# Flamingo-style block: gated attention, mixture of experts, quantised feed-forward

A Trainium2 kernel in raw Bass, and a series of changes to it. Each change is traced through the code, then its result is given.

The kernel runs as stages, each with its own semaphores and one instruction stream per engine. `stage_norm` lets DVE normalise 128-row tiles with ACT's square root, then PE transposes them and ACT and DVE split the result into a high and a low part. `stage_attention` loops over head groups i and four query blocks u of 512: PE computes scores into two PSUM slots, ACT applies Exp, and PE multiplies the probabilities by the values. Beside the scores PE and DVE find the row maxima two blocks ahead with `max_step`, and at block `NEXT_AT` = 2 PE, ACT and DVE project keys and queries of the next group into `kn_hi`, `kmask` and `qdiag`. SP lays operands by DMA, and counting semaphores such as `proj_read`, `next_ready`, `max_used` and `q_laid` order the engines.

## The inputs

The reference program's inputs, by name, type and shape:

~~~text
x: float32 [1, 2048, 256]
ctx_1024: float32 [1, 1601, 256]
mask_BxS2_bk0: bool [1, 1601]
g_xattn: float32 [2]
g_ffn: float32 [2]
L0_xattn_g1: float32 [256]
L0_xattn_b1: float32 [256]
L0_xattn_g2: float32 [256]
L0_xattn_b2: float32 [256]
L0_xattn_Wq: float32 [256, 1024]
L0_xattn_Wkv: float32 [256, 2048]
L0_xattn_Wout: float32 [1024, 256]
L0_ffn_router_w: float32 [256, 8]
L0_ffn_router_b: float32 [8]
L0_ffn_W1: float32 [8, 256, 128]
L0_ffn_b1: float32 [8, 128]
L0_ffn_W2: float32 [8, 128, 256]
L0_ffn_b2: float32 [8, 256]
L1_xattn_Wq: float32 [256, 256]
L1_xattn_bq: float32 [256]
L1_xattn_Wk: float32 [256, 256]
L1_xattn_bk: float32 [256]
L1_xattn_Wv: float32 [256, 256]
L1_xattn_bv: float32 [256]
L1_xattn_Wo: float32 [256, 256]
L1_xattn_bo: float32 [256]
L1_ffn_w_gate: float32 [1024, 256]
L1_ffn_w_up: float32 [1024, 256]
L1_ffn_w_down: float32 [256, 1024]
~~~

## The kernel

This version passes the check below. Parts that the changes do not touch are left out, as marked.

~~~python
import concourse.bass as bass
from concourse import mybir
from contextlib import ExitStack
FP32 = mybir.dt.float32
FP16 = mybir.dt.float16
BF16 = mybir.dt.bfloat16
ALU = mybir.AluOpType
ACT = mybir.ActivationFunctionType
AX = mybir.AxisListType
P = 128
D = 256
DC = D // P
TOK = 2048
NX = TOK // P
CTX = 1601
NCT = -(-CTX // P)
CTXP = NCT * P
CTX_LAST = CTX - (NCT - 1) * P
QB = 512
NU = TOK // QB
HALF = P // 2
EPS = 1e-5
WSCALE = 16.0
MASKED = -1e30
RY = 3
AHEAD = 2
NEXT_AT = NU - AHEAD
LATE = 5
NE, EF = 8, 128
FF = 1024
ROUND = 1.5 * 2.0 ** 23
def wait(eng, sem, value):
    if not isinstance(value, int) or value > 0:
        eng.wait_ge(sem, value)
def split_even(n, parts):
    return [(j + 1) * n // parts - j * n // parts for j in range(parts)]
class Semaphores:
    def __init__(self, nc, tag):
        self.nc, self.tag, self.all = nc, tag, []
    def __call__(self, name):
        self.all.append(self.nc.alloc_semaphore(f"{self.tag}_{name}"))
# ... lines 42 to 50 left out
def allocate(nc, ctx):
    m = Memory()
    def sb(name, shape, dt=FP32):
        return ctx.enter_context(nc.sbuf_tensor(name, shape, dt))
# ... lines 55 to 61 left out
    m.slot = [ctx.enter_context(nc.psum_tensor(f"slot{n}", [P, 1024], FP32)) for n in range(2)]
    m.bank = [ctx.enter_context(nc.psum_tensor(f"bank{n}", [P, 512], FP32)) for n in range(2)]
    m.wide = ctx.enter_context(nc.psum_tensor("wide", [P, 1024], FP32))
    return m
def stage_setup(nc, m, x_in, gates_in):
    with Semaphores(nc, "setup") as sem, ExitStack() as ctx:
        gates = ctx.enter_context(nc.sbuf_tensor("gates_raw", [P, 4], FP32))
# ... lines 69 to 73 left out
        def _(sp):
            sp.dma_start(gates[:, :], gates_in[0:1, :].broadcast_to([P, 4])).then_inc(gates_sem, 16)
            sp.dma_start(m.x[:, :, :], x_in.rearrange("(t p) d -> p t d", p=P)).then_inc(x_in_sem, 16)
            sp.wait_ge(x_in_sem, 16)
        @block.gpsimd
        def _(pool):
            nc.gpsimd.memset(m.ident[:, :], 0.0).then_inc(zeroed, 1)
            pool.wait_ge(zeroed, 1)
            nc.gpsimd.affine_select(out=m.ident[:, :], in_=m.ident[:, :], compare_op=ALU.not_equal, fill=1.0,
                                    base=0, pattern=[[-1, P]], channel_multiplier=1)
        @block.scalar
        def _(act):
            act.wait_ge(gates_sem, 16)
            nc.scalar.activation(m.tg[:, :], gates[:, :], ACT.Tanh)
def stage_norm(nc, m, tag, src, nt, hi=None, lo=None, norms=1, affine=None, load=None, rows=None):
    groups = [list(range(a, min(a + 4, nt))) for a in range(0, nt, 4)] if rows is None else []
    with Semaphores(nc, tag) as sem, ExitStack() as ctx:
        def sb(name, shape, dt=FP32):
            return ctx.enter_context(nc.sbuf_tensor(f"{tag}_{name}", shape, dt))
        stats = sb("stats", [P, nt, 6])
        mv = sb("mv", [P, nt, 2])
        std = sb("std", [P, nt])
        rstd = sb("rstd", [P, nt])
        eps = sb("eps", [P, 1])
        xn = sb("xn", [P, nt, D]) if rows is None else rows
        y = sb("y", [P, 2, 512])
        gb = sb("gb", [P, 2, DC])
        loaded, gb_loaded = sem("loaded"), sem("gb_loaded")
        padded, eps_set, stats_done = sem("padded"), sem("eps_set"), sem("stats_done")
        aggregated, std_done, rstd_done, normed = sem("aggregated"), sem("std_done"), sem("rstd_done"), sem("normed")
        turned, y_ready, hi_done, lo_done = sem("turned"), sem("y_ready"), sem("hi_done"), sem("lo_done")
        block = ctx.enter_context(nc.Block())
        n_load = 0
        if load is not None:
            n_load = 1 + (CTX_LAST < P)
        @block.sync
        def _(sp):
            if load is not None:
                full = (nt - 1) * P
                sp.dma_start(src[:, 0:nt - 1, :], load[0:full, :].rearrange("(t p) d -> p t d", p=P)).then_inc(loaded, 16)
                sp.wait_ge(padded, 1)
                sp.dma_start(src[0:CTX_LAST, nt - 1, :], load[full:full + CTX_LAST, :]).then_inc(loaded, 16)
            if affine is not None:
                sp.dma_start(gb[:, :, :], affine).then_inc(gb_loaded, 16)
        @block.vector
        def _(dve):
            nc.vector.memset(eps[:, :], EPS).then_inc(eps_set, 1)
            if load is not None:
                nc.vector.memset(src[:, nt - 1, :], 0.0).then_inc(padded, 1)
                dve.wait_ge(loaded, 16 * n_load)
            for r in range(norms):
                a = src if r == 0 else xn
                if r:
                    dve.wait_ge(normed, nt * r)
                for t in range(nt):
                    nc.vector.bn_stats(stats[:, t, :], a[:, t, :]).then_inc(stats_done, 1)
                for t in range(nt):
                    dve.wait_ge(stats_done, r * nt + t + 1)
                    nc.vector.bn_aggr(mv[:, t, :], stats[:, t, :]).then_inc(aggregated, 1)
                dve.wait_ge(std_done, r + 1)
                nc.vector.reciprocal(rstd[:, :], std[:, :]).then_inc(rstd_done, 1)
                dve.wait_ge(rstd_done, r + 1)
                dve.wait_ge(aggregated, (r + 1) * nt)
                for t in range(nt):
                    nc.vector.tensor_scalar(xn[:, t, :], a[:, t, :], mv[:, t, 0:1], rstd[:, t:t + 1],
                                            ALU.subtract, ALU.mult).then_inc(normed, 1)
            for g, tiles in enumerate(groups):
                w = len(tiles) * P
                for c in range(DC):
                    n = g * DC + c
                    dve.wait_ge(hi_done, n + 1)
                    nc.vector.tensor_tensor(lo[:, c, g * 512:g * 512 + w], y[:, n % 2, 0:w],
                                            hi[:, c, g * 512:g * 512 + w], ALU.subtract).then_inc(lo_done, 1)
        @block.scalar
        def _(act):
            act.wait_ge(eps_set, 1)
            for r in range(norms):
                act.wait_ge(aggregated, (r + 1) * nt)
                nc.scalar.activation(std[:, :], mv[:, :, 1], ACT.Sqrt, bias=eps[:, 0:1]).then_inc(std_done, 1)
            if affine is not None:
                act.wait_ge(gb_loaded, 16)
            for g, tiles in enumerate(groups):
                w = len(tiles) * P
                for c in range(DC):
                    n = g * DC + c
                    act.wait_ge(turned, n + 1)
                    if n >= 2:
                        act.wait_ge(lo_done, n - 1)
                    if affine is None:
                        nc.scalar.activation(y[:, n % 2, 0:w], m.slot[n % 2][:, 0:w], ACT.Copy).then_inc(y_ready, 1)
                    else:
                        nc.scalar.activation(y[:, n % 2, 0:w], m.slot[n % 2][:, 0:w], ACT.Identity,
                                             bias=gb[:, 1, c:c + 1], scale=gb[:, 0, c:c + 1]).then_inc(y_ready, 1)
                    act.wait_ge(y_ready, n + 1)
                    nc.scalar.activation(hi[:, c, g * 512:g * 512 + w], y[:, n % 2, 0:w], ACT.Copy).then_inc(hi_done, 1)
        @block.tensor
        def _(pe):
            for g, tiles in enumerate(groups):
                pe.wait_ge(normed, (norms - 1) * nt + tiles[-1] + 1)
                for c in range(DC):
                    n = g * DC + c
                    if n >= 2:
                        pe.wait_ge(y_ready, n - 1)
                    for j, t in enumerate(tiles):
                        last = nc.tensor.transpose(m.slot[n % 2][:, j * P:(j + 1) * P], xn[:, t, c * P:(c + 1) * P],
                                                   m.ident[:, :])
                    last.then_inc(turned, 1)
class Attention:
    def __init__(self, name, latents, head, heads, q_scale, biased, gate):
# ... lines 183 to 193 left out
        self.nl = NX if latents else 0
        self.nt = self.nl + NCT
        self.keys = self.nt * P
        self.kchunks = [(a, 512, True) for a in range(0, self.nl * P, 512)]
        self.kchunks += [(self.nl * P + a, min(512, CTXP - a), False) for a in range(0, CTXP, 512)]
        self.vgroups = [list(range(a, min(a + 4, self.nt))) for a in range(0, self.nt, 4)]
        self.qblock = P // heads
        self.nblock = QB // self.qblock
        self.mchunks = [(a, 512, False) for a in range(0, self.nl * P, 512)]
        self.mchunks += [(a, CTXP // 4, True) for a in range(0, CTXP, CTXP // 4)]
        self.msteps = len(self.mchunks) * self.nblock
        n = 4 if latents else 2
        self.kparts = [(j * self.nt // n, (j + 1) * self.nt // n) for j in range(n)]
        self.pool_tiles = [t for t in range(self.nt) if t * 20 // 29 != (t + 1) * 20 // 29] if not self.stacked else []
        self.dve_tiles = [t for t in range(self.nt) if t not in self.pool_tiles] if not self.stacked else []
        if self.stacked:
            self.raw_at, self.den_after, self.att_at, self.out_after = 3, 4, 10, 14
        else:
            self.raw_at, self.den_after, self.att_at, self.out_after = 2, 4, 10, 13
        self.turn_after, self.res_at = 7, self.out_after + 2
def stage_attention(nc, m, a, w_in, wo_in, mask_in, bv_in=None, bo_in=None):
    NT, NL, KEYS = a.nt, a.nl, a.keys
    NK, NV = len(a.kchunks), len(a.vgroups)
    NKQ = NK + NU
    MS = a.msteps
    G, PITCH, QW, NB, RP = a.heads, a.pitch, a.qblock, a.nblock, a.ring
    PAIRS = G // 2
    NS = NT * PAIRS
    STEPS, TILES = NU * NS, NU * NT
    n_pass = 1 if a.stacked else 2
    with Semaphores(nc, a.name) as sem, ExitStack() as ctx:
        def sb(name, shape, dt=FP32):
            return ctx.enter_context(nc.sbuf_tensor(f"{a.name}_{name}", shape, dt))
# ... lines 227 to 257 left out
        mcol_u8 = sb("mcol_u8", [P, NCT], mybir.dt.uint8)
        mbias = sb("mask_bias", [P, NT])
        if a.biased:
            qk_bias, bscale = sb("qk_bias", [P, 2]), sb("bias_scale", [P, 2])
            bv = sb("bv", [P, a.groups, P])
            bo = sb("bo", [P, D])
            bos = sb("bo_gated", [P, D])
        w_loaded, w_split, wo_loaded = sem("w_loaded"), sem("w_split"), sem("wo_loaded")
        split16, wscale_set = sem("w_scaled"), sem("wscale_set")
        mask_loaded, bias_loaded = sem("mask_loaded"), sem("bias_loaded")
        zeros_set, prep = sem("zeros_set"), sem("prep")
        proj_done, proj_read = sem("proj_done"), sem("proj_read")
        y_used, hi_ready = sem("y_used"), sem("hi_ready")
        next_ready, kmask_part = sem("next_ready"), sem("kmask_part")
        k_laid = [sem(f"k_laid{c}") for c in range(len(a.kparts))]
        q_laid = [sem(f"q_laid{u}") for u in range(NU)]
        scores_ready, probs_ready, av_done = sem("scores_ready"), sem("probs_ready"), sem("av_done")
        added_v, added_p = sem("added_v"), sem("added_p")
        raw_ready = sem("raw_ready")
        den_ready, inverted = sem("den_ready"), sem("inverted")
# ... lines 278 to 282 left out
        block = ctx.enter_context(nc.Block())
        def summed(tiles, i, u, n):
            return (i * NU + u) * (len(tiles) - 1) + n + 1
        def place(i, u):
            return i * NU + u + 1
        wide = [m.wide[:, n * 512:(n + 1) * 512] for n in range(2)]
        slots = []
        for u in range(NU):
            for t in range(NS):
                slots.append(("scores", u, t))
                if t == a.out_after:
                    slots.append(("out", u, 0))
        room = []
        for u in range(NU):
            rooms = [(t, z) for t in range(LATE * PAIRS if u == NEXT_AT else 0, NS) for z in range(3)
                     if z < 2 or t % PAIRS == PAIRS - 1]
            room.append(dict(zip(rooms, split_even(MS, len(rooms)))))
        places = [[sum(r.get((t, z), 0) for z in range(3)) for t in range(NS)] for r in room]
        def bank_of(n):
            return m.slot[(n // 2) % 2][:, (n % 2) * 512:(n % 2) * 512 + 512]
        def consumed(k, i):
            kind, u, t = slots[k]
            if kind == "scores":
                return probs_ready, i * STEPS + u * NS + t + 1
            return gated_ready, place(i, u)
        def ahead(i, u):
            return i * NU + u + AHEAD
        def groups_before(it):
            return it * NKQ + (it - 1) * NV if not isinstance(it, int) or it else 0
# ... lines 312 to 314 left out
        def _(sp):
            sp.dma_start(w_st[:, :], w_in[0, :, :]).then_inc(w_loaded, 16)
            sp.dma_start(valid_u8[:, :], mask_in[0][0:1, :].broadcast_to([P, CTXP])).then_inc(mask_loaded, 16)
            sp.dma_start(mcol_u8[:, :], mask_in[1]).then_inc(mask_loaded, 16)
            if a.biased:
                sp.dma_start(bv[:, :, :].rearrange("p n c -> p (n c)"), bv_in[0:1, :].broadcast_to([P, a.groups * P])).then_inc(bias_loaded, 16)
                sp.dma_start(bo[:, :], bo_in[0:1, :].broadcast_to([P, D])).then_inc(bias_loaded, 16)
            sp.wait_ge(zeros_set, 1)
            def lay_q(u, i):
                wait(sp, scores_ready, i * STEPS + (u + 1) * NS if i is not None else 0)
                c = slice(u * QB, (u + 1) * QB)
                for h in range(G):
# ... lines 327 to 334 left out
                    for dst, src in parts:
                        sp.dma_start(dst, src).then_inc(q_laid[u], 16)
            def lay_shift(i, u):
                sp.wait_ge(shift_ready, i * NU + u + 1)
                for h in range(G):
                    dst = q_op[h][-1][HALF:HALF + 1, u * QB:(u + 1) * QB].rearrange("o (j q) -> o j q", q=QW)
                    sp.dma_start(dst, shift[:, h * QW:(h + 1) * QW]).then_inc(shift_laid, 16)
            def lay_k(n, i):
                lo, hi = a.kparts[n]
                wait(sp, scores_ready, i * STEPS + (NU - 1) * NS + hi * PAIRS if i is not None else 0)
                c = slice(lo * P, hi * P)
                for h in range(G):
# ... lines 347 to 354 left out
                    for dst, src in parts:
                        sp.dma_start(dst, src).then_inc(k_laid[n], 16)
            def group(i, last=False):
                if not last:
                    sp.wait_ge(w_split, i + 2)
                    sp.wait_ge(zeros_set, 1)
                    sp.dma_start(w_st[:, :], w_in[i + 2, :, :]).then_inc(w_loaded, 16)
                lay_shift(i, 1)
                sp.wait_ge(out_ready, place(i, 0))
                sp.wait_ge(zeros_set, 1)
                sp.dma_start(wo[:, :], wo_in[i, :, :]).then_inc(wo_loaded, 16)
                lay_shift(i, 2)
                if last:
                    lay_shift(i, 3)
                    return
                sp.wait_ge(next_ready, i + 2)
                lay_q(0, i)
                lay_q(1, i)
                lay_shift(i, 3)
                lay_q(2, i)
                lay_k(0, i)
                lay_shift(i + 1, 0)
                for n in range(1, len(a.kparts)):
                    lay_k(n, i)
                lay_q(3, i)
            sp.wait_ge(w_split, 1)
            sp.dma_start(w_st[:, :], w_in[1, :, :]).then_inc(w_loaded, 16)
            sp.wait_ge(next_ready, 1)
            for n in range(len(a.kparts)):
                lay_k(n, None)
# ... lines 385 to 391 left out
        def _(pool):
# ... lines 393 to 411 left out
            def add(i, u, t):
# ... lines 413 to 423 left out
                nc.gpsimd.tensor_tensor(acc_p[:, u % 2, :], before, prob[:, k % RP, :], ALU.add).then_inc(added_p, 1)
            def group(i, last=False):
                for u in range(NU):
                    for t in range(NS):
                        if u == NU - 1 and t == 0 and not last:
                            pool.wait_ge(proj_read, groups_before(i + 2))
                            split(i + 2)
                        if t == a.att_at:
                            divide(i, u)
                        if t == a.res_at:
                            residual(i, u)
                        if t in a.pool_tiles:
                            add(i, u, t)
# ... lines 437 to 451 left out
        def _(act):
            def project_values(it):
                g0, y0 = groups_before(it), y_before(it)
                for n, tiles in enumerate(a.vgroups):
# ... lines 456 to 458 left out
                    if a.biased:
                        act.wait_ge(y_used, y0 + n - RY + 1)
                        nc.scalar.activation(y[:, n % RY, 0:w], src, ACT.Copy, scale=1.0 / WSCALE).then_inc(proj_read, 1)
                    else:
                        dst = val[:, tiles[0]:tiles[-1] + 1, :].rearrange("p t c -> p (t c)")
                        nc.scalar.activation(dst, src, ACT.Copy, scale=1.0 / WSCALE).then_inc(proj_read, 1)
            def project_next(it, n0):
                g0, y0, yn = groups_before(it), y_before(it), n0 if a.biased else 0
                for j in range(NKQ):
                    n, b = n0 + j, (yn + j) % RY
                    w = a.kchunks[j][1] if j < NK else QB
                    act.wait_ge(proj_done, g0 + n + 1)
                    wait(act, y_used, y0 + yn + j - RY + 1)
                    src = bank_of(n)[:, 0:w]
                    scale = (1.0 if j < NK else a.q_scale) / WSCALE
                    if a.biased:
                        bias = qk_bias[:, 1:2] if j < NK else qk_bias[:, 0:1]
                        nc.scalar.activation(y[:, b, 0:w], src, ACT.Identity, bias=bias, scale=scale).then_inc(proj_read, 1)
                    else:
                        nc.scalar.activation(y[:, b, 0:w], src, ACT.Copy, scale=scale).then_inc(proj_read, 1)
            def take_raw(i, u):
                act.wait_ge(av_done, (i * NU + u) * NT + 1)
                nc.scalar.activation(att[:, :], m.bank[(u - 1) % 2][:, :], ACT.Copy).then_inc(raw_ready, 1)
            def gate_outputs(i, u, slot):
                act.wait_ge(out_ready, place(i, u))
                nc.scalar.activation(gated[:, :], m.slot[slot][:, :], ACT.Copy, scale=m.tg[:, a.gate:a.gate + 1]).then_inc(gated_ready, 1)
            def group(i, last=False):
                project_values(i + 1)
                if not a.stacked:
                    act.wait_ge(added_p, summed(a.pool_tiles, i, 0, 0))
                    act.wait_ge(added_v, summed(a.dve_tiles, i, 0, 0))
                for u in range(NU):
                    if u == NEXT_AT and not last:
                        project_next(i + 1, NV)
                    for t in range(NS):
                        k = u * NS + t
                        if t == a.raw_at:
                            take_raw(i, u)
                        if t == a.out_after + 1:
                            gate_outputs(i, u, slots.index(("out", u, 0)) % 2)
                        act.wait_ge(scores_ready, i * STEPS + k + 1)
                        if k >= RP:
                            o = (k - RP) // PAIRS
                            act.wait_ge(av_done, i * TILES + o + 2)
                            for tiles, added in ((a.pool_tiles, added_p), (a.dve_tiles, added_v)):
                                if o % NT in tiles:
                                    act.wait_ge(added, summed(tiles, i, o // NT, max(tiles.index(o % NT), 1)))
                        slot = slots.index(("scores", u, t))
                        nc.scalar.activation(prob[:, k % RP, :], m.slot[slot % 2][:, :], ACT.Exp,
                                             bias=mbias[:, t // PAIRS:t // PAIRS + 1]).then_inc(probs_ready, 1)
            act.wait_ge(prep, 1)
            project_next(0, 0)
            with act.Fori(0, a.groups - 1) as i:
                group(i)
            group(a.groups - 1, last=True)
            take_raw(a.groups, 0)
            gate_outputs(a.groups, 0, 0)
        @block.vector
        def _(dve):
            chain = [0]
            link_sem = sem("dve_chain")
            def link(ins):
                chain[0] += 1
                ins.then_inc(link_sem, 1)
                dve.wait_ge(link_sem, chain[0])
            nc.vector.memset(mbias[:, :], 0.0)
            nc.vector.memset(qdiag[:, :, :, :], 0.0)
            nc.vector.memset(wo[:, :], 0.0)
            nc.vector.memset(m.bank[1][:, :], 1.0)
            if not a.stacked:
                nc.vector.memset(ones[:, :], 1.0)
                nc.vector.memset(acc_v[:, 1, :], 1.0)
                nc.vector.memset(acc_p[:, 1, :], 1.0)
            if a.stacked:
                row = m.ident[:, :].rearrange("p (g c) -> p g c", c=PITCH)[:, :, PITCH // 2:PITCH // 2 + 1]
                nc.vector.tensor_copy(spread[:, :].rearrange("p (g c) -> p g c", c=PITCH), row.broadcast_to([P, G, PITCH]))
            for h in range(G):
                for op, v in ((k_op, 1.0), (q_op, 0.0)):
                    t = op[h][-1]
                    lo = 0 if a.stacked else HALF
                    link(nc.vector.memset(t[lo:P, :], 0.0))
                    link(nc.vector.memset(t[HALF:HALF + 1, :], v))
            nc.vector.memset(rden[:, :], 0.0).then_inc(zeros_set, 1)
            dve.wait_ge(mask_loaded, 32)
            nc.vector.tensor_copy(valid[:, :], valid_u8[:, :])
            link(nc.vector.tensor_scalar(mbias[:, NL:NT], mcol_u8[:, :], -1.0, -MASKED, ALU.add, ALU.mult))
            if a.biased:
                dve.wait_ge(bias_loaded, 32)
                ones_cols = bv[:, :, :].rearrange("p n (h c) -> p (n h) c", c=PITCH)[:, :, PITCH // 2:]
                link(nc.vector.memset(ones_cols, 1.0))
                link(nc.vector.tensor_scalar(bos[:, :], bo[:, :], m.tg[:, a.gate:a.gate + 1], None, ALU.mult))
                for t in range(NX):
                    ins = nc.vector.tensor_tensor(m.x[:, t, :], m.x[:, t, :], bos[:, :], ALU.add)
                link(ins)
            nc.vector.memset(rden[:, 0:1], 0.0).then_inc(prep, 1)
            nc.vector.memset(rden[:, 1:2], 0.0).then_inc(av_done, 1)
            nc.vector.memset(rden[:, 2:3], 0.0).then_inc(added_p, 1)
            nc.vector.memset(rden[:, 3:4], 0.0).then_inc(added_v, 1)
            nc.vector.memset(rden[:, 4:5], 0.0).then_inc(res_added, 1)
            def project_values(it, group):
                g0 = groups_before(it)
                for n, tiles in enumerate(a.vgroups if a.biased else []):
                    w = len(tiles)
                    dve.wait_ge(proj_read, g0 + n + 1)
                    row = bv[:, group:group + 1, :] if isinstance(group, int) else bv[:, bass.ds(group, 1), :]
                    nc.vector.tensor_tensor(val[:, tiles[0]:tiles[-1] + 1, :],
                                            y[:, n % RY, 0:w * P].rearrange("p (t c) -> p t c", c=P),
                                            row.broadcast_to([P, w, P]), ALU.add).then_inc(y_used, 1)
            def project_next(it, n0):
                g0, yn = groups_before(it), n0 if a.biased else 0
                for c in range(len(a.kparts)):
                    wait(dve, k_laid[c], it * 16 * 3 * G)
                for j in range(NKQ):
                    key = j < NK
                    if not key:
                        wait(dve, q_laid[j - NK], it * 16 * 3 * G)
                    c0, w = a.kchunks[j][:2] if key else ((j - NK) * QB, QB)
                    hi, lo = (kn_hi, kn_lo) if key else (qn_hi, qn_lo)
                    own = y[:, (yn + j) % RY, 0:w]
                    dve.wait_ge(proj_read, g0 + n0 + j + 1)
                    nc.vector.tensor_copy(hi[:, c0:c0 + w], own).then_inc(hi_ready, 1)
                    dve.wait_ge(hi_ready, it * NKQ + j + 1)
                    nc.vector.tensor_tensor(lo[:, c0:c0 + w], own, hi[:, c0:c0 + w], ALU.subtract).then_inc(y_used, 1)
                    if key and not a.kchunks[j][2]:
                        b0 = c0 - NL * P
                        km = kmask[:, b0:b0 + w]
                        nc.vector.scalar_tensor_tensor(km, hi[:, c0:c0 + w], k0[:, 0:1], valid[:, b0:b0 + w],
                                                       ALU.subtract, ALU.mult).then_inc(kmask_part, 1)
                        dve.wait_ge(kmask_part, it * (NK - NL // 4) + (j - NL // 4) + 1)
                        nc.vector.tensor_scalar(km, km, k0[:, 0:1], None, ALU.add)
                    if not key:
                        for h in range(G):
                            r = slice(h * PITCH, (h + 1) * PITCH)
                            b = c0 // QW
                            ins = nc.vector.tensor_copy(qdiag[r, b:b + NB, h, :],
                                                        hi[r, c0:c0 + w].rearrange("p (b q) -> p b q", q=QW))
                ins.then_inc(next_ready, 1)
            def max_step(unit, s):
                c, j = s // NB, s % NB
                w = a.mchunks[c][1]
                if s == 0:
                    wait(dve, neg_ready, unit)
                dve.wait_ge(max_ready, unit * MS + s + 1)
                nc.vector.reduce_max(part_max[:, j:j + 1, c], wide[s % 2][:, 0:w], AX.X).then_inc(max_used, 1)
            def max_of_unit(unit):
                dve.wait_ge(max_used, unit * MS + MS)
                nc.vector.tensor_reduce(neg_max[:, :], part_max[:, :, :], AX.X, ALU.max, negate=True).then_inc(neg_ready, 1)
            def shift_of_unit(unit):
                dve.wait_ge(neg_turned, unit + 1)
                wait(dve, shift_laid, unit * 16 * G)
                nc.vector.tensor_copy(shift[:, :], wide[0][0:NB, 0:P]).then_inc(shift_ready, 1)
            def add(i, u, t):
                if t not in a.dve_tiles[1:]:
                    return
# ... lines 613 to 618 left out
                else:
                    before = acc_v[:, u % 2, :]
                    dve.wait_ge(added_v, summed(a.dve_tiles, i, u, n))
                nc.vector.tensor_tensor(acc_v[:, u % 2, :], before, prob[:, k % RP, :], ALU.add).then_inc(added_v, 1)
            def invert(i, u, piece):
                if piece == 0:
                    dve.wait_ge(den_ready, place(i, u))
                c = slice(piece * P, (piece + 1) * P)
                ins = nc.vector.reciprocal(rden[:, c], m.bank[(u - 1) % 2][:, c])
                if piece == QB // P - 1:
                    ins.then_inc(inverted, 1)
            def group(i, last=False):
                project_values(i + 1, i)
                for u in range(NU):
                    finding = not last or u < AHEAD
                    if u == NEXT_AT and not last:
                        project_next(i + 1, NV)
                    s = 0
                    for t in range(NS):
                        if 0 <= t - a.den_after - 1 < QB // P:
                            invert(i, u, t - a.den_after - 1)
                        if t == a.turn_after + 1 and (not last or u < AHEAD + 1):
                            shift_of_unit(ahead(i, u) - 1)
                        for _ in range(places[u][t] if finding else 0):
                            max_step(ahead(i, u), s)
                            s += 1
                        if not a.stacked:
                            if t:
                                add(i, u, t - 1)
                            elif u:
                                add(i, u - 1, NT - 1)
                    if finding:
                        max_of_unit(ahead(i, u))
                if not a.stacked:
                    add(i, NU - 1, NT - 1)
# ... lines 654 to 667 left out
        def _(pe):
            def project_values(it):
                g0 = groups_before(it)
                pe.wait_ge(w_split, it + 1)
                for n, tiles in enumerate(a.vgroups):
                    wait(pe, proj_read, g0 + n - 3 if n >= 4 else 0)
# ... lines 674 to 680 left out
                    ins.then_inc(proj_done, 1)
            def project_next(it, n0):
                g0 = groups_before(it)
                wait(pe, w_split, 1 if n0 == 0 else 0)
                for j in range(NKQ):
                    n, key = n0 + j, j < NK
                    c0, w, tokens = a.kchunks[j] if key else ((j - NK) * QB, QB, True)
                    src = (m.xh, m.xl) if tokens else (m.ch, m.cl)
                    c1 = c0 if tokens else c0 - NL * P
                    wait(pe, proj_read, g0 + n - 3 if n >= 4 else 0)
                    for q, (wt, half) in enumerate([(w_hi, 0), (w_hi, 1), (w_lo, 0)]):
                        for c in range(DC):
                            ins = nc.tensor.matmul(bank_of(n)[:, 0:w], weights(wt, 1 if key else 0, c), src[half][:, c, c1:c1 + w],
                                                   start=(q == 0 and c == 0), stop=(q == 2 and c == DC - 1))
                    ins.then_inc(proj_done, 1)
            max_before = [None, None]
            def max_step(unit, s, u):
                c, j = s // NB, s % NB
                first, w, masked = a.mchunks[c]
                wide_free(unit, s % 2)
                src = (kmask if masked else kn_hi)[:, first:first + w]
                nc.tensor.matmul(wide[s % 2][:, 0:w], qdiag[:, u * NB + j, :, :].rearrange("p h q -> p (h q)"), src,
                                 start=True, stop=True).then_inc(max_ready, 1)
                max_before[s % 2] = (max_used, s + 1)
            def wide_free(unit, bank):
                if max_before[bank] is None:
                    wait(pe, max_used, unit * MS)
                elif max_before[bank][0] is max_used:
                    pe.wait_ge(max_used, unit * MS + max_before[bank][1])
                else:
                    pe.wait_ge(shift_ready, unit)
# ... lines 712 to 721 left out
            def scores(i, u, s, k, groups, beside):
                t, first_head = s // PAIRS, s % PAIRS * 2
                if s == 0:
                    pe.wait_ge(q_laid[u], (i + 1) * 16 * 3 * G)
                    pe.wait_ge(shift_laid, (i * NU + u + 1) * 16 * G)
                for n, (lo, _) in enumerate(a.kparts):
                    if u == 0 and s == lo * PAIRS:
                        pe.wait_ge(k_laid[n], (i + 1) * 16 * 3 * G)
                free_slot(i, k, groups)
                for z in range(2):
                    h = first_head + z
                    for n in range(n_pass):
                        ins = nc.tensor.matmul(m.slot[k % 2][:, z * QB:(z + 1) * QB], k_op[h][n][:, t * P:(t + 1) * P],
                                               q_op[h][n][:, u * QB:(u + 1) * QB], start=(n == 0), stop=(n == n_pass - 1))
                    if z:
                        ins.then_inc(scores_ready, 1)
                    beside(z)
            def values(i, u, t, groups):
                k = (u * NT + t) * PAIRS
                if k == 0:
                    if a.biased:
                        pe.wait_ge(y_used, groups)
                pe.wait_ge(probs_ready, i * STEPS + k + PAIRS)
                for h in range(G):
                    r = slice(h * PITCH, (h + 1) * PITCH)
                    ins = nc.tensor.matmul(m.bank[u % 2][r, :], val[:, t, r], prob[:, (k + h // 2) % RP, h % 2 * QB:(h % 2 + 1) * QB],
                                           start=(t == 0), stop=(t == NT - 1), tile_position=(0, h * PITCH))
                ins.then_inc(av_done, 1)
            def sums(i, u):
                pe.wait_ge(raw_ready, place(i, u))
                if a.stacked:
                    nc.tensor.matmul(m.bank[(u - 1) % 2][:, :], spread[:, :], att[:, :], start=True, stop=True).then_inc(den_ready, 1)
                    return
                pe.wait_ge(added_v, summed(a.dve_tiles, i, u, 0))
# ... lines 756 to 768 left out
            def group(i, last=False):
                project_values(i + 1)
                groups = groups_before(i + 1) + NV
                k = 0
                for u in range(NU):
                    if u == NEXT_AT and not last:
                        values(i, u - 1, NT - 1, groups)
                        project_next(i + 1, NV)
                        groups = groups_before(i + 1) + NV + NKQ
                    step = [0]
                    max_before[:] = [None, None]
                    finding = not last or u < AHEAD
                    for t in range(NS):
                        if u == NEXT_AT and not last and t == LATE * PAIRS:
                            pe.wait_ge(next_ready, i + 2)
                        def beside(z):
                            for _ in range(room[u].get((t, z), 0) if finding else 0):
                                max_step(ahead(i, u), step[0], (u + AHEAD) % NU)
                                step[0] += 1
                        scores(i, u, t, k, groups, beside)
                        k += 1
                        if t % PAIRS == PAIRS - 1:
                            if t >= PAIRS:
                                values(i, u, t // PAIRS - 1, groups)
                            elif u and (u != NEXT_AT or last):
                                values(i, u - 1, NT - 1, groups)
                            beside(2)
                        if t == a.den_after:
                            sums(i, u)
                        if t == a.out_after:
                            free_slot(i, k, groups)
                            outputs(i, u, k % 2)
                            k += 1
                        if t == a.turn_after and (not last or u < AHEAD + 1):
                            turn(ahead(i, u))
                values(i, NU - 1, NT - 1, groups)
            pe.wait_ge(prep, 1)
            project_next(0, 0)
            pe.wait_ge(next_ready, 1)
            for u in range(AHEAD):
                max_before[:] = [None, None]
# ... lines 810 to 818 left out
def stage_experts(nc, m, gate, rw_in, rb_in, w1_in, b1_in, w2_in, b2_in):
    NB = TOK // QB
    STEPS = NB * NE
    with Semaphores(nc, "moe") as sem, ExitStack() as ctx:
        def sb(name, shape, dt=FP32):
            return ctx.enter_context(nc.sbuf_tensor(f"moe_{name}", shape, dt))
# ... lines 825 to 855 left out
        def _(sp):
            sp.wait_ge(zeroed, 1)
            sp.dma_start(rw[:, :, :], rw_in.rearrange("(c p) e -> p c e", p=P)).then_inc(loaded, 16)
            sp.dma_start(b2[0:NE, :], b2_in).then_inc(loaded, 16)
            sp.dma_start(b1[:, :], b1_in).then_inc(loaded, 16)
            sp.dma_start(rb[:, :], rb_in[0:1, :].broadcast_to([P, NE])).then_inc(loaded, 16)
            for c in range(DC):
                sp.dma_start(w1[:, c, :, :], w1_in[:, c * P:(c + 1) * P, :].rearrange("e p f -> p e f")).then_inc(loaded, 16)
            sp.dma_start(w2[:, :, :], w2_in.rearrange("e f d -> f e d")).then_inc(loaded, 16)
        @block.gpsimd
        def _(pool):
            for n, (w, hi, lo, _) in enumerate(splits):
                pool.wait_ge(w_hi_done, 2 * n + 2)
                nc.gpsimd.tensor_tensor(flat(lo), flat(w), flat(hi), ALU.subtract).then_inc(w_ready, 1)
# ... lines 870 to 894 left out
            def link(ins):
                chain[0] += 1
                ins.then_inc(dvec, 1)
                dve.wait_ge(dvec, chain[0])
# ... lines 899 to 1012 left out
def stage_quantised(nc, m, xn, gate, wg_in, wu_in, wd_in):
    KF = FF // P
    with Semaphores(nc, "ffn") as sem, ExitStack() as ctx:
        def sb(name, shape, dt=FP32):
            return ctx.enter_context(nc.sbuf_tensor(f"ffn_{name}", shape, dt))
# ... lines 1018 to 1036 left out
        def _(sp):
            for n, w in enumerate((wg_in, wu_in)):
                sp.dma_start(wf[n][:, :].rearrange("p (c f) -> p c f", c=DC), w.rearrange("(c p) f -> p c f", p=P)).then_inc(w_loaded, 16)
            sp.dma_start(wf[2][:, :].rearrange("p (k d) -> p k d", k=KF), wd_in.rearrange("(k p) d -> p k d", p=P)).then_inc(w_loaded, 16)
# ... lines 1041 to 1043 left out
            def link(ins):
                chain[0] += 1
                ins.then_inc(dvec, 1)
                dve.wait_ge(dvec, chain[0])
# ... lines 1048 to 1106 left out
        def _(act):
            act.wait_ge(scales_ready, 1)
            for t in range(NX):
                act.wait_ge(gate_ready, t + 1)
                if t >= 2:
                    act.wait_ge(h_done, t - 1)
                nc.scalar.activation(sg[:, t % 2, :], m.slot[0][:, :], ACT.Silu, scale=gs[:, t:t + 1]).then_inc(silu_done, 1)
                if t:
                    take_h(t - 1, act)
            take_h(NX - 1, act)
# ... lines 1117 to 1162 left out
def stage_context(nc, m, ctxt_in):
    with Semaphores(nc, "context") as sem, ExitStack() as ctx:
        c32 = ctx.enter_context(nc.sbuf_tensor("ctx_t", [P, DC, CTXP], FP32))
# ... lines 1166 to 1170 left out
        def _(sp):
            sp.dma_start(c32[:, :, 0:CTX], ctxt_in.rearrange("(c p) t -> p c t", p=P)).then_inc(loaded, 16)
        @block.gpsimd
        def _(pool):
            nc.gpsimd.memset(c32[:, :, CTX:CTXP], 0.0).then_inc(padded, 1)
        @block.vector
        def _(dve):
            dve.wait_ge(loaded, 16)
            dve.wait_ge(padded, 1)
            for c in range(DC):
                nc.vector.tensor_copy(m.ch[:, c, :], c32[:, c, :]).then_inc(hi_done, 1)
            for c in range(DC):
                dve.wait_ge(hi_done, c + 1)
                nc.vector.tensor_tensor(m.cl[:, c, :], c32[:, c, :], m.ch[:, c, :], ALU.subtract)
# ... lines 1185 to 1189 left out
        def _(sp):
            sp.dma_start(out.rearrange("(t p) d -> p t d", p=P), m.x[:, :, :]).then_inc(stored, 16)
            sp.wait_ge(stored, 16)
def flamingo_kernel(nc, t, out, stages=4):
    with ExitStack() as ctx:
        m = allocate(nc, ctx)
        stage_setup(nc, m, t["x"], t["gates"])
        if stages >= 1:
            with nc.sbuf_tensor("ctx_rows", [P, NCT, D], FP32) as rows:
# ... lines 1199 to 1209 left out
        if stages >= 4:
            with nc.sbuf_tensor("xn_rows", [P, NX, D], FP32) as rows:
# ... lines 1212 to 1261 left out
def kernel(**inputs):
# ... lines 1263 to 1267 left out
    t = {k[3:]: nc.dram_tensor(k, v.shape, mybir.dt.from_np(v.dtype), kind="ExternalInput").ap() for k, v in arrays.items()}
    out = nc.dram_tensor("out_x", (TOK, D), FP32, kind="ExternalOutput").ap()
# ... lines 1270 to 1273 left out
~~~

## The check

Each version is built for the chip and then run in the instruction-level simulator with its race detector on. The run must end, and the outputs must be finite and agree with the reference within bounds. A version can fail by a data race (a PSUM bank conflict among them), a semaphore race, a deadlock, NaN or inf, wrong values, a read of memory that it has not written, or a refusal by the build. The simulator fills memory that was never written with NaN and refuses most reads of bytes that still belong to an earlier tile.

## Change 1, to the kernel above

~~~diff
--- before.py
+++ after.py
@@ -25,7 +25,6 @@
 RY = 3
 AHEAD = 2
 NEXT_AT = NU - AHEAD
-LATE = 5
 NE, EF = 8, 128
 FF = 1024
 ROUND = 1.5 * 2.0 ** 23
@@ -292,12 +291,10 @@
                 slots.append(("scores", u, t))
                 if t == a.out_after:
                     slots.append(("out", u, 0))
-        room = []
-        for u in range(NU):
-            rooms = [(t, z) for t in range(LATE * PAIRS if u == NEXT_AT else 0, NS) for z in range(3)
-                     if z < 2 or t % PAIRS == PAIRS - 1]
-            room.append(dict(zip(rooms, split_even(MS, len(rooms)))))
-        places = [[sum(r.get((t, z), 0) for z in range(3)) for t in range(NS)] for r in room]
+        rooms = [(t, z) for t in range(NS) for z in range(3) if z < 2 or t % PAIRS == PAIRS - 1]
+        taken = split_even(MS, len(rooms))
+        room = dict(zip(rooms, taken))
+        places = [sum(room.get((t, z), 0) for z in range(3)) for t in range(NS)]
         def bank_of(n):
             return m.slot[(n // 2) % 2][:, (n % 2) * 512:(n % 2) * 512 + 512]
         def consumed(k, i):
@@ -639,7 +636,7 @@
                             invert(i, u, t - a.den_after - 1)
                         if t == a.turn_after + 1 and (not last or u < AHEAD + 1):
                             shift_of_unit(ahead(i, u) - 1)
-                        for _ in range(places[u][t] if finding else 0):
+                        for _ in range(places[t] if finding else 0):
                             max_step(ahead(i, u), s)
                             s += 1
                         if not a.stacked:
@@ -775,14 +772,13 @@
                         values(i, u - 1, NT - 1, groups)
                         project_next(i + 1, NV)
                         groups = groups_before(i + 1) + NV + NKQ
+                        pe.wait_ge(next_ready, i + 2)
                     step = [0]
                     max_before[:] = [None, None]
                     finding = not last or u < AHEAD
                     for t in range(NS):
-                        if u == NEXT_AT and not last and t == LATE * PAIRS:
-                            pe.wait_ge(next_ready, i + 2)
                         def beside(z):
-                            for _ in range(room[u].get((t, z), 0) if finding else 0):
+                            for _ in range(room.get((t, z), 0) if finding else 0):
                                 max_step(ahead(i, u), step[0], (u + AHEAD) % NU)
                                 step[0] += 1
                         scores(i, u, t, k, groups, beside)
~~~

This change drops LATE, spreads the maximum steps over the whole of every block u through one shared room and places, and moves PE's wait on next_ready ahead of the scores of block NEXT_AT. Two things are to be checked: whether DVE can raise next_ready to i + 2 without work PE issues after that wait, and whether room and places give PE and DVE the same max_step sequence.

DVE calls `project_next(i + 1, NV)` in front of block 2's `for t in range(NS)`, and its last copy raises next_ready to i + 2. It waits for k_laid and q_laid at (i + 1) * 48 * G, copies that SP lays for group i behind scores of group i - 1, or behind no scores where `i` is None. It also waits for proj_read. ACT raises that in its own `project_next`, also ahead of block 2's steps, from proj_done of matmuls PE issued before the wait and y_used from DVE. No link is work behind PE's wait, so it is met.

The shares of `split_even(MS, len(rooms))` telescope to exactly MS. PE spends `room` through `beside(0)`, `beside(1)` and `beside(2)`; DVE spends `places[t]`, the sum over the same z. Both step s from 0 to MS - 1 with equal counts at each t, and PE's turn after t = 7 matches DVE's `shift_of_unit` before the steps of t = 8.

Every `max_step` of block 2 now follows next_ready. In the last group `finding` is false there, so nothing needs the skipped wait.

Verdict: it passes the check.

Result: the version passed the check.

## Change 2, on top of change 1

~~~diff
--- before.py
+++ after.py
@@ -772,7 +772,6 @@
                         values(i, u - 1, NT - 1, groups)
                         project_next(i + 1, NV)
                         groups = groups_before(i + 1) + NV + NKQ
-                        pe.wait_ge(next_ready, i + 2)
                     step = [0]
                     max_before[:] = [None, None]
                     finding = not last or u < AHEAD
~~~

This change deletes PE's wait for next_ready to reach i + 2, which stood after project_next and before the steps of block NEXT_AT. Two things are to be checked: whether PE's max_step reads of qdiag, kn_hi and kmask are ordered after DVE's writes of them for the next group, and whether the waits on next_ready that remain cover the copies SP makes in lay_q and lay_k.

For each query chunk DVE's `project_next` issues the copy into qn_hi, the subtraction with `.then_inc(y_used, 1)`, and only then G copies into qdiag. `ins.then_inc(next_ready, 1)` after the last chunk is what marks those copies. PE's first `max_step` of block 2 has u = (2 + 2) % 4 = 0 and reads `qdiag` block 0, filled from chunk j = NK.

In front of that read `wide_free` asks for max_used at unit * MS, which DVE reaches with block 1's steps, before its `project_next`. A complete wait on proj_read reaches further, but not far enough: ACT's last projection, j = NKQ - 1, waits for y_used through chunk NKQ - 1 - RY = NK, since NKQ = NK + 4. Chunk NK's subtraction stands ahead of its qdiag copies, so PE's read is unordered against them.

SP keeps `sp.wait_ge(next_ready, i + 2)` ahead of `lay_q(0, i)` and `lay_k(0, i)`, so its copies are covered. They feed the next group's scores and hold back no `max_step` of block 2. The read of qdiag is a data race.

Verdict: it fails with a data race.

Result: the version failed with a data race.

~~~text
RaceCondition: Single-core race (core 0)
READ(a0_q_diag) without proper synchronization with prior op WRITE(a0_q_diag) which is DVE instruction #534, but this READ is only synchronized with DVE instructions through #533.
Prior Instruction I-4397 : DVE TensorCopy out=[dt.float16@a0_q_diag_set:[[4096, 64], [128, 8], [1, 64]]] in=[dt.float16@a0_qn_hi_set:[[2048, 64], [1, 512]]] 
Current Instruction I-7330 :  PE Matmult wait:S[a0_max_used]>=R[PE_tmp_7327] out=[dt.float32@wide_set:[[1024, 128], [1, 512]]] in=[dt.float16@a0_kn_hi_set:[[3712, 128], [1, 512]], dt.float16@a0_q_diag_set:[[4096, 128], [1, 128]]] start_tensor_calc=True stop_tensor_calc=True tile_size=(128, 128) tile_position=(0, 0)  update:S[a0_max_ready]++1
~~~

## Change 3, to the kernel above

~~~diff
--- before.py
+++ after.py
@@ -506,8 +506,9 @@
                         slot = slots.index(("scores", u, t))
                         nc.scalar.activation(prob[:, k % RP, :], m.slot[slot % 2][:, :], ACT.Exp,
                                              bias=mbias[:, t // PAIRS:t // PAIRS + 1]).then_inc(probs_ready, 1)
+            act.wait_ge(w_split, 1)
+            project_next(0, 0)
             act.wait_ge(prep, 1)
-            project_next(0, 0)
             with act.Fori(0, a.groups - 1) as i:
                 group(i)
             group(a.groups - 1, last=True)
@@ -521,8 +522,7 @@
                 chain[0] += 1
                 ins.then_inc(link_sem, 1)
                 dve.wait_ge(link_sem, chain[0])
-            nc.vector.memset(mbias[:, :], 0.0)
-            nc.vector.memset(qdiag[:, :, :, :], 0.0)
+            link(nc.vector.memset(mbias[:, :], 0.0))
             nc.vector.memset(wo[:, :], 0.0)
             nc.vector.memset(m.bank[1][:, :], 1.0)
             if not a.stacked:
@@ -532,13 +532,6 @@
             if a.stacked:
                 row = m.ident[:, :].rearrange("p (g c) -> p g c", c=PITCH)[:, :, PITCH // 2:PITCH // 2 + 1]
                 nc.vector.tensor_copy(spread[:, :].rearrange("p (g c) -> p g c", c=PITCH), row.broadcast_to([P, G, PITCH]))
-            for h in range(G):
-                for op, v in ((k_op, 1.0), (q_op, 0.0)):
-                    t = op[h][-1]
-                    lo = 0 if a.stacked else HALF
-                    link(nc.vector.memset(t[lo:P, :], 0.0))
-                    link(nc.vector.memset(t[HALF:HALF + 1, :], v))
-            nc.vector.memset(rden[:, :], 0.0).then_inc(zeros_set, 1)
             dve.wait_ge(mask_loaded, 32)
             nc.vector.tensor_copy(valid[:, :], valid_u8[:, :])
             link(nc.vector.tensor_scalar(mbias[:, NL:NT], mcol_u8[:, :], -1.0, -MASKED, ALU.add, ALU.mult))
@@ -547,9 +540,6 @@
                 ones_cols = bv[:, :, :].rearrange("p n (h c) -> p (n h) c", c=PITCH)[:, :, PITCH // 2:]
                 link(nc.vector.memset(ones_cols, 1.0))
                 link(nc.vector.tensor_scalar(bos[:, :], bo[:, :], m.tg[:, a.gate:a.gate + 1], None, ALU.mult))
-                for t in range(NX):
-                    ins = nc.vector.tensor_tensor(m.x[:, t, :], m.x[:, t, :], bos[:, :], ALU.add)
-                link(ins)
             nc.vector.memset(rden[:, 0:1], 0.0).then_inc(prep, 1)
             nc.vector.memset(rden[:, 1:2], 0.0).then_inc(av_done, 1)
             nc.vector.memset(rden[:, 2:3], 0.0).then_inc(added_p, 1)
~~~

This change makes ACT wait on w_split before project_next(0, 0) and on prep after it, and removes from DVE's setup several memsets, the zeros_set increment and the addition of bos to m.x. Two things are to be checked: whether every wait on zeros_set has an increment that satisfies it, and whether qdiag and the padding rows of k_op and q_op are written before PE reads them.

The deleted `nc.vector.memset(rden[:, :], 0.0).then_inc(zeros_set, 1)` carried the increment for `sp.wait_ge(zeros_set, 1)`, which still stands ahead of SP's lays. SP stops there, a second fault, but a deadlock shows only once nothing can move. The w_in[0] and mask loads are issued earlier, and DVE's `project_next` for it = 0 has thresholds `it * 16 * 3 * G` = 0, so next_ready reaches 1 without SP.

DVE fills only `qdiag[r, b:b + NB, h, :]`, the PITCH rows of head h. PE's `max_step` takes `qdiag[:, u * NB + j, :, :]`, all 128 rows across all G heads. In head 0's columns the rows from PITCH on got their zeros from the deleted memset of qdiag. The groups begin at unit `ahead(0, 0)` = 2, so units 0 and 1 belong to PE's `for u in range(AHEAD)`, directly after `pe.wait_ge(next_ready, 1)`.

That matmul reads unwritten bytes of qdiag. The padding rows of k_op and q_op lost their memsets too, but PE reads them in `scores`, behind q_laid, which the stopped SP does not raise.

Verdict: it reads memory that it has not written, or goes out of bounds.

Result: the version read memory that it had not written, or went out of bounds.

~~~text
RuntimeError: Attempt to read data for sbuf tensor a0_q_diag (id: 43) accessed memory that's partially uninitialized
~~~

## Change 4, to the kernel above

~~~diff
--- before.py
+++ after.py
@@ -94,12 +94,14 @@
         mv = sb("mv", [P, nt, 2])
         std = sb("std", [P, nt])
         rstd = sb("rstd", [P, nt])
+        var2 = sb("var2", [P, nt])
         eps = sb("eps", [P, 1])
         xn = sb("xn", [P, nt, D]) if rows is None else rows
         y = sb("y", [P, 2, 512])
         gb = sb("gb", [P, 2, DC])
         loaded, gb_loaded = sem("loaded"), sem("gb_loaded")
         padded, eps_set, stats_done = sem("padded"), sem("eps_set"), sem("stats_done")
+        var2_done = sem("var2_done")
         aggregated, std_done, rstd_done, normed = sem("aggregated"), sem("std_done"), sem("rstd_done"), sem("normed")
         turned, y_ready, hi_done, lo_done = sem("turned"), sem("y_ready"), sem("hi_done"), sem("lo_done")
         block = ctx.enter_context(nc.Block())
@@ -121,22 +123,27 @@
             if load is not None:
                 nc.vector.memset(src[:, nt - 1, :], 0.0).then_inc(padded, 1)
                 dve.wait_ge(loaded, 16 * n_load)
-            for r in range(norms):
-                a = src if r == 0 else xn
-                if r:
-                    dve.wait_ge(normed, nt * r)
-                for t in range(nt):
-                    nc.vector.bn_stats(stats[:, t, :], a[:, t, :]).then_inc(stats_done, 1)
-                for t in range(nt):
-                    dve.wait_ge(stats_done, r * nt + t + 1)
-                    nc.vector.bn_aggr(mv[:, t, :], stats[:, t, :]).then_inc(aggregated, 1)
-                dve.wait_ge(std_done, r + 1)
-                nc.vector.reciprocal(rstd[:, :], std[:, :]).then_inc(rstd_done, 1)
-                dve.wait_ge(rstd_done, r + 1)
-                dve.wait_ge(aggregated, (r + 1) * nt)
-                for t in range(nt):
-                    nc.vector.tensor_scalar(xn[:, t, :], a[:, t, :], mv[:, t, 0:1], rstd[:, t:t + 1],
-                                            ALU.subtract, ALU.mult).then_inc(normed, 1)
+            for t in range(nt):
+                nc.vector.bn_stats(stats[:, t, :], src[:, t, :]).then_inc(stats_done, 1)
+            for t in range(nt):
+                dve.wait_ge(stats_done, t + 1)
+                nc.vector.bn_aggr(mv[:, t, :], stats[:, t, :]).then_inc(aggregated, 1)
+            dve.wait_ge(std_done, 1)
+            nc.vector.reciprocal(rstd[:, :], std[:, :]).then_inc(rstd_done, 1)
+            dve.wait_ge(rstd_done, 1)
+            dve.wait_ge(aggregated, nt)
+            if norms == 2:
+                nc.vector.tensor_tensor(var2[:, :], mv[:, :, 1], rstd[:, :], ALU.mult).then_inc(rstd_done, 1)
+                dve.wait_ge(rstd_done, 2)
+                nc.vector.tensor_tensor(var2[:, :], var2[:, :], rstd[:, :], ALU.mult).then_inc(var2_done, 1)
+                dve.wait_ge(std_done, 2)
+                nc.vector.reciprocal(var2[:, :], std[:, :]).then_inc(rstd_done, 1)
+                dve.wait_ge(rstd_done, 3)
+                nc.vector.tensor_tensor(rstd[:, :], rstd[:, :], var2[:, :], ALU.mult).then_inc(rstd_done, 1)
+                dve.wait_ge(rstd_done, 4)
+            for t in range(nt):
+                nc.vector.tensor_scalar(xn[:, t, :], src[:, t, :], mv[:, t, 0:1], rstd[:, t:t + 1],
+                                        ALU.subtract, ALU.mult).then_inc(normed, 1)
             for g, tiles in enumerate(groups):
                 w = len(tiles) * P
                 for c in range(DC):
~~~

This change replaces DVE's loop over norms in stage_norm by one pass, which for norms == 2 folds the second normalisation into rstd through var2. Two things are to be checked: whether ACT's second Sqrt reads var2 after var2_done and waits only for an aggregated count that DVE reaches, and whether PE's wait on normed asks for a count that DVE reaches.

ACT's loop still runs `act.wait_ge(aggregated, (r + 1) * nt)` for each r and then takes the Sqrt of `mv[:, :, 1]`. DVE now issues `bn_aggr` once per tile, so aggregated ends at nt. With norms == 2 and nt = NX = 16, ACT's second pass waits for 32 and DVE supplies 16.

The circle closes at once. DVE raises var2_done and stops at `dve.wait_ge(std_done, 2)`. The second increment of std_done sits on ACT's second Sqrt. That Sqrt stands behind aggregated at 32, and all 16 increments are already spent, with no further `bn_aggr` in DVE's stream. Had the Sqrt run, a second fault would appear: it reads mv, not var2, and ACT waits on var2_done nowhere in the stage. ACT comes to the wait on aggregated first.

PE asks for normed at `(norms - 1) * nt + tiles[-1] + 1`, which is 16 + 3 + 1 = 20 for the first group. DVE's only normalising loop stands behind the blocked wait and would raise normed to 16. DVE, ACT and PE are all stopped: a deadlock.

Verdict: it deadlocks.

Result: the version deadlocked.

~~~text
DeadlockException: Deadlock detected!
simulate(): machine quiescent with 34 timeline(s) still parked — deadlock:
  core 0 I-350: parked on SemWait { wait: SyncWait { sync_type: semaphore, id: 107, ant_name: Some("nx0_std_done"), wait_mode: sem_ge_imm, wait_value: Some(2), wait_reg: None }, receive_overhead_ns: 7 }
  core 0 I-352: parked on DeviceAcquire { device: Engine { engine: DVE, component: WAIT_STAGE }, role: OTHER, parts: DeviceParts { mask: 65535, mode: 0 } }
  core 0 I-354: parked on DeviceAcquire { device: Engine { engine: DVE, component: WAIT_STAGE }, role: OTHER, parts: DeviceParts { mask: 65535, mode: 0 } }
  core 0 I-355: parked on DeviceAcquire { device: Engine { engine: DVE, component: WAIT_STAGE }, role: OTHER, parts: DeviceParts { mask: 65535, mode: 0 } }
[cut]
~~~
